# A change to a kernel

A Trainium2 kernel in raw Bass. Each change is traced through the code before it is run; then its result is given, and at the end why.

## The inputs

From the reference program:

~~~python
kernel_name = 'mk_conv_preact_d2_conv_nchw64_r2_425499'
~~~

The reference program's inputs, by name, type and shape:

~~~text
x: float32 [16, 32, 128, 128]
L0_conv_att_w1: float32 [17, 32]
L0_conv_bn_gamma: float32 [17]
L0_conv_bn_beta: float32 [17]
L0_conv_att_w2: float32 [4, 17]
L0_conv_weight: float32 [4, 32, 1, 3, 3]
L0_conv_conv1_w: float32 [32, 32]
L0_conv_conv1_b: float32 [32]
L1_conv_w_hidden: float32 [192, 32]
L1_conv_w_dw: float32 [192, 1, 3, 3]
L1_conv_norm_w: float32 [64]
L1_conv_norm_b: float32 [64]
L1_conv_w_out: float32 [32, 64]
~~~

## The kernel

This version passes the check below. Parts that the changes do not touch are left out, as marked.

~~~python
from contextlib import ExitStack
from itertools import islice
import numpy as np
import concourse.bass as bass
from concourse import mybir
EPS = 1e-5
TEMPERATURE = 30.0
X_SCALE = 256.0
TINY = 1e-30
TABLES = {"tables": (("identity", 128), ("inverse", 64), ("w_out", 64)),
          "weights": (("quarter_mean", 128), ("eye", 32), ("w1", 128), ("w2", 4), ("dyn_w", 36), ("conv1", 32),
                      ("conv1_b", 1), ("gamma", 1), ("beta", 1), ("hidden_qk", 32), ("dw_qk", 9), ("hidden_v", 32),
                      ("dw_v", 9), ("norm_w", 1), ("norm_b", 1))}
def constants():
    p = np.arange(128)
    same_channel = (p[:, None] % 32 == p[None, :] % 32).astype(np.float32)
    out = {"identity": np.eye(128, dtype=np.float32), "quarter_mean": same_channel / 4}
    out["eye"] = np.tile(np.eye(32, dtype=np.float32), (4, 1))
    u, v = np.meshgrid(np.arange(8), np.arange(8), indexing="ij")
    u, v = u.ravel(), v.ravel()
    spectra = np.zeros((9, 3, 64, 10, 10), np.float64)
    for dy in range(3):
# ... lines 23 to 29 left out
    row, tap = np.divmod(np.arange(72), 9)
# ... lines 31 to 33 left out
    out["inverse"] = (np.concatenate([np.cos(a) + np.sin(a), np.sin(a) - np.cos(a)]) / 64).astype(np.float32)
    return out
def build(nc, t, out):
    f32, f16 = mybir.dt.float32, mybir.dt.float16
    ALU, ACT, X_AXIS = mybir.AluOpType, mybir.ActivationFunctionType, mybir.AxisListType.X
    x = t["x"]
    NB, C, H, W = x.shape
    PIX = H * W
    Q = 4
    QPIX = PIX // Q
    NCH = QPIX // 512
    WP = W + 2
    HALF = H // 2 + 2
    BAND = H // Q + 2
    WIN = 100
    LAST = 2 * NB - 1
    def dram(name, shape, dt):
        return nc.dram_tensor(name, shape, dt, kind="Internal").ap()
# ... lines 52 to 54 left out
    with ctx:
        def sb(name, cols, dt=f32, rows=128):
            return ctx.enter_context(nc.sbuf_tensor(name, [rows, cols], dt))[:, :]
        banks = [ctx.enter_context(nc.psum_tensor(f"bank{i}", [128, 512], f32))[:, :] for i in range(8)]
        def semaphore(name):
            return ctx.enter_context(nc.semaphore(name))
        def positive(value):
            return not isinstance(value, int) or value > 0
        s_small_in = semaphore("small_in")
        s_x_in = [semaphore(f"x_in{s}") for s in range(3)]
        s_x2_out = [semaphore(f"x2_out{s}") for s in range(3)]
        s_pads_stored = semaphore("pads_stored")
        s_xn_out = semaphore("xn_out")
        s_transforms_in = semaphore("transforms_in")
        s_xs_in = [semaphore(f"xs_in{s}") for s in range(2)]
        s_res_in = semaphore("res_in")
        s_out_stored = semaphore("out_stored")
        s_x_edges = semaphore("x_edges")
        s_pads_zero = semaphore("pads_zero")
        s_pool_consts = semaphore("pool_consts")
        s_win_room = semaphore("win_room")
        s_prep = semaphore("prep")
        s_prep_qk = semaphore("prep_qk")
        s_prep_v = semaphore("prep_v")
        s_qk_t = semaphore("qk_t")
        s_v_t = semaphore("v_t")
        s_hidden_hi = semaphore("hidden_hi")
        s_v_hi = semaphore("v_hi")
        s_low_qk = semaphore("low_qk")
        s_low_parts = semaphore("low_parts")
        s_taps_mm = semaphore("taps_mm")
        s_taps = semaphore("taps")
        s_g_mm = semaphore("g_mm")
        s_g_ready = semaphore("g_ready")
        s_st = {k: semaphore(f"st{k}") for k in (1, 2)}
        s_mv = semaphore("mv")
        s_mean_mm = semaphore("mean_mm")
        s_dev = semaphore("dev")
        s_dev_sq = semaphore("dev_sq")
        s_varq = semaphore("varq")
        s_var_mm = semaphore("var_mm")
        s_ve = semaphore("ve")
        s_rstd = semaphore("rstd")
        s_neg_mean = semaphore("neg_mean")
        s_centred = semaphore("centred")
        s_halo_zero = semaphore("halo_zero")
        s_shift1 = semaphore("shift1")
        s_quarter_xn = semaphore("quarter_xn")
        s_pooled_mm = semaphore("pooled_mm")
        s_pooled = semaphore("pooled")
        s_hid_mm = semaphore("hid_mm")
        s_hid = semaphore("hid")
        s_hid_relu = semaphore("hid_relu")
        s_logit_mm = semaphore("logit_mm")
        s_neg_max = semaphore("neg_max")
        s_neg_max_t = semaphore("neg_max_t")
        s_gate_exp = semaphore("gate_exp")
        s_gate_den = semaphore("gate_den")
        s_gate = semaphore("gate")
        s_chan_scale = semaphore("chan_scale")
        s_exps = semaphore("exps")
        s_exp_inv = semaphore("exp_inv")
        s_att = semaphore("att")
        s_att_mm = semaphore("att_mm")
        s_att_all = semaphore("att_all")
        s_agg = semaphore("agg")
        s_taps_w = semaphore("taps_w")
        s_conv_w = semaphore("conv_w")
        s_conv_mm = semaphore("conv_mm")
        s_x2_ready = semaphore("x2_ready")
        s_scale2 = semaphore("scale2")
        s_shift2 = semaphore("shift2")
        s_xh_ready = semaphore("xh_ready")
        s_x2n_ready = semaphore("x2n_ready")
        s_xl_ready = semaphore("xl_ready")
        s_win_ready = semaphore("win_ready")
        s_hidden_mm = semaphore("hidden_mm")
        s_h_ready = semaphore("h_ready")
        s_q_mm = semaphore("q_mm")
        s_q_copied = semaphore("q_copied")
        s_k_mm = semaphore("k_mm")
        s_prod_ready = semaphore("prod_ready")
        s_inverse_mm = semaphore("inverse_mm")
        s_y_ready = semaphore("y_ready")
        s_part_sums = semaphore("part_sums")
        s_sums = semaphore("sums")
        s_neg_mu = semaphore("neg_mu")
        s_y_centred = semaphore("y_centred")
        s_squared = semaphore("squared")
        s_sq_sums = semaphore("sq_sums")
        s_var_eps = semaphore("var_eps")
        s_root = semaphore("root")
        s_y_norm = semaphore("y_norm")
        s_turned = semaphore("turned")
        s_t_copied = semaphore("t_copied")
        s_v_mm = semaphore("v_mm")
        s_gated = semaphore("gated")
        s_project_mm = semaphore("project_mm")
        s_res_done = semaphore("res_done")
        def at(ap, offset, *dims):
            return bass.AP(tensor=ap.tensor, offset=ap.offset + offset, ap=[ap.ap[0]] + [list(d) for d in dims])
        v_banks = [banks[5], banks[7], banks[3]]
        taps_banks = [banks[5], banks[6]]
        WORDS = 53200
        arena = sb("arena", WORDS)
        top = [0]
        def take(cols, dt=f32):
            words = cols if dt == f32 else (cols + 1) // 2
            a = arena[:, top[0]:top[0] + words]
            top[0] += words
            assert top[0] <= WORDS, top[0]
            return a if dt == f32 else a.bitcast(dt)
# ... lines 167 to 172 left out
        small = {}
# ... lines 174 to 179 left out
        tiny = {n: take(c) for n, c in (("v_scale", 1), ("v_shift", 1), ("part_sums", 64), ("neg_mu", 64),
                                        ("sq_sums", 16), ("var_eps", 16), ("rstd", 16))}
# ... lines 182 to 203 left out
        hwin = take(128 * 128)
        Y = take(64 * 64)
        q_sb = [take(512) for _ in range(4)]
        prod = [take(512) for _ in range(2)]
        squares = take(1024)
# ... lines 209 to 213 left out
        G_q = take(64 * 64)
        G_k = take(64 * 128)
        win = [take(1632, f16) for _ in range(2)]
        block = ctx.enter_context(nc.Block())
        def image(b):
            return b if 0 <= b < NB else None
        def psum_of(t, r):
            return banks[r] if t == 0 else banks[(4, 5, 6, 0)[r]]
        PIECES = ((0, 0), (0, 1), (0, 2), (0, 3), (1, 3), (1, 0), (1, 1), (1, 2))
# ... lines 223 to 315 left out
        def _(pool):
# ... lines 317 to 342 left out
            def roots(u):
                for p in range(8):
                    pool.wait_ge(s_var_eps, 8 * u + p + 1)
                    slot = slice(8 * (p % 2), 8 * (p % 2) + 8)
                    pool.tensor_tensor(tiny["rstd"][:, slot], tiny["var_eps"][:, slot], powers, ALU.pow).then_inc(s_root, 1)
                    pool.wait_ge(s_root, 8 * u + p + 1)
# ... lines 349 to 351 left out
        def _(pe):
# ... lines 353 to 390 left out
            TAPS = ((0, 1), (0, 0), (0, 2), (1, 0), (1, 2), (2, 0), (2, 2), (1, 1), (2, 1))
# ... lines 392 to 432 left out
            t_bank, f_bank, i_bank = banks[4], banks[6], banks[7]
            def hidden_group(u, g, ring):
                if g % 4 == 0:
                    pe.wait_ge(s_win_ready, 8 * u + g // 4 + 1)
                if g < 2 and positive(16 * u):
                    pe.wait_ge(s_q_copied, 16 * u)
                if ring == 4 and g == 1:
                    pe.wait_ge(s_x2_ready, NCH * NB)
                if positive(32 * u + g + 1 - ring):
                    pe.wait_ge(s_h_ready, 32 * u + g + 1 - ring)
                w = win[g // 4 % 2]
                for i in range(4):
                    first = (4 * (g % 4) + i) * WIN
                    for low, high in ((0, 64), (64, WIN)):
                        mm = pe.matmul(banks[g % ring][low:high, 128 * i:128 * i + 128], w[:, first + low:first + high], hidden_w,
                                       start=True, stop=True)
                mm.then_inc(s_hidden_mm, 1)
            def v_chunk(u, half, k, jr, groups, between):
                chunk = 2 * k + jr
                if chunk == 1:
                    pe.wait_ge(s_y_ready, 8 * (u + 1))
                if chunk > 2:
                    pe.wait_ge(s_gated, 8 * u + chunk - 2)
                for tap in range(9):
                    dy, dx = tap // 3, tap % 3
                    for s in range(2):
                        row = 8 * (2 * s + jr) + dy
                        mm = pe.matmul(v_banks[chunk % 3][64 * s:64 * s + 64, :], v_w[:, 64 * tap:64 * tap + 64],
                                       at(xs[half], row * WP + 32 * k + dx, [32 * WP, 2], [WP, 8], [1, 32]),
                                       start=tap == 0, stop=tap == 8)
                    if (tap + 1) * groups // 9 > tap * groups // 9:
                        between()
                mm.then_inc(s_v_mm, 1)
            def turn(u, k, jr):
                pe.wait_ge(s_y_norm, 8 * u + 2 * k + jr + 1)
                if k + jr > 0:
                    pe.wait_ge(s_t_copied, 8 * u + 2 * k + jr)
                for i in range(4):
                    tr = pe.transpose(t_bank[:, 128 * i:128 * i + 128],
                                      at(Y, 8 * k + 4 * jr + i, [32, 128]), ident)
                tr.then_inc(s_turned, 1)
            def project(u, k):
                if k > 0:
                    pe.wait_ge(s_res_done, 4 * u + k)
                for jr in range(2):
                    pe.wait_ge(s_gated, 8 * u + 2 * k + jr + 1)
                    mm = pe.matmul(f_bank[64 * jr:64 * jr + 64, :], small["w_out"], gated[jr], start=True, stop=True)
                mm.then_inc(s_project_mm, 1)
            def front(u, half, tail):
                groups = iter(range(32 if u is not None else 0))
                def hidden(n=1):
                    for g in islice(groups, n):
                        hidden_group(u, g, 4 if tail is None else 3)
                if tail is None:
                    hidden(8)
                    beside(NB, 5)
                    hidden(8)
                    beside(NB, 7)
                    hidden(16)
                    return
                v_half = 1 - half
                v_chunk(tail, v_half, 0, 0, 6, hidden)
                v_chunk(tail, v_half, 0, 1, 6, hidden)
                turn(tail, 0, 0)
                v_chunk(tail, v_half, 1, 0, 4, hidden)
                turn(tail, 0, 1)
                hidden(1)
                for k in range(1, 4):
                    v_chunk(tail, v_half, k, 1, 3, hidden)
                    project(tail, k - 1)
                    turn(tail, k, 0)
                    if k < 3:
                        v_chunk(tail, v_half, k + 1, 0, 3, hidden)
                    if k < 3 or u is None:
                        turn(tail, k, 1)
            def spectral(u, tail):
                def inverse(n):
                    pe.wait_ge(s_prod_ready, 16 * u + n + 1)
                    if n % 2 == 0:
                        if positive(8 * u + n // 2):
                            pe.wait_ge(s_y_ready, 8 * u + n // 2)
                    if n == 0 and tail is not None:
                        pe.wait_ge(s_gated, 8 * u)
                    for lam in range(2):
                        mm = pe.matmul(i_bank[64 * lam:64 * lam + 64, 256 * (n % 2):256 * (n % 2) + 256], small["inverse"],
                                       at(prod[n % 2], 64 * lam, [128, 4], [1, 64]), start=True, stop=True)
                    mm.then_inc(s_inverse_mm, 1)
                pe.wait_ge(s_h_ready, 32 * (u + 1))
                for n in range(16):
                    if positive(16 * u + n - 1):
                        pe.wait_ge(s_q_copied, 16 * u + n - 1)
                    for i in range(4):
                        ch = 4 * n + i
                        half = i % 2
                        mm = pe.matmul(banks[n % 2][64 * half:64 * half + 64, 128 * (i // 2):128 * (i // 2) + 128],
                                       G_q[0:WIN, 64 * ch:64 * ch + 64], hwin[0:WIN, 128 * ch:128 * ch + 128], start=True, stop=True)
                    mm.then_inc(s_q_mm, 1)
                    if n == 0 and tail is not None:
                        turn(tail, 3, 1)
                    if positive(16 * u + n - 1):
                        pe.wait_ge(s_prod_ready, 16 * u + n - 1)
                    for i in range(4):
                        ch = 4 * n + i
                        mm = pe.matmul(banks[2 + n % 2][:, 128 * i:128 * i + 128], G_k[0:WIN, 128 * ch:128 * ch + 128],
                                       hwin[0:WIN, 128 * (64 + ch):128 * (64 + ch) + 128], start=True, stop=True)
                    mm.then_inc(s_k_mm, 1)
                    if n == 1 and tail is not None:
                        project(tail, 3)
                    if n > 0:
                        inverse(n - 1)
                inverse(15)
            front(0, 0, None)
            spectral(0, None)
            with pe.Fori(0, NB - 1) as b:
                for half in (1, 0):
                    u = 2 * b + 2 - half
                    front(u, half, u - 1)
                    spectral(u, u - 1)
            front(LAST, 1, LAST - 1)
            spectral(LAST, LAST - 1)
# ... lines 553 to 555 left out
        def _(act):
# ... lines 557 to 563 left out
            def evacuate(b, k):
                if k == 0 and b > 2:
                    act.wait_ge(s_xl_ready, 4 * (b - 2))
                t, r = PIECES[k]
                act.wait_ge(s_conv_mm, NCH * b + (r + 1 if t == 0 else 8))
                act.activation(x2[b % 3][:, columns(k)], psum_of(t, r), ACT.Identity, bias=tiny[f"x2_bias{b % 2}"]).then_inc(s_x2_ready, 1)
# ... lines 570 to 580 left out
            def high(b, i):
                if b is not None:
                    rows = slice(16 * i, 16 * i + 16)
                    act.wait_ge(s_x2n_ready, 2 * b + 1 + i)
                    if b == 0:
                        act.wait_ge(s_pads_stored, 32)
                    if b > 0:
                        act.wait_ge(s_xn_out, 128 * b)
                    act.activation(xh.rearrange("p (h w) -> p h w", w=WP)[:, rows, 1:W + 1],
                                   x2[b % 3].rearrange("p (h w) -> p h w", w=W)[:, rows, :], ACT.Copy).then_inc(s_xh_ready, 1)
# ... lines 591 to 634 left out
            Y_sq = Y.rearrange("p (s c j) -> p s c j", s=2, j=32)
            def windows_out(u, g, ring):
                pr, k = g // 4, g % 4
                first = 64 * (pr // 4) + 32 * (pr // 2 % 2) + 8 * k + 4 * (pr % 2)
                act.wait_ge(s_hidden_mm, 32 * u + g + 1)
                act.activation(h_rows[0:WIN, :, first:first + 4],
                               banks[g % ring][0:WIN, :].rearrange("p (i c) -> p c i", i=4), ACT.Copy).then_inc(s_h_ready, 1)
            def square(u, p):
                act.wait_ge(s_y_centred, 8 * u + p + 1)
                if p > 1:
                    act.wait_ge(s_sq_sums, 8 * u + p - 1)
                act.activation(squares[:, 512 * (p % 2):512 * (p % 2) + 512].rearrange("p (s c j) -> p s c j", s=2, j=4),
                               Y_sq[:, :, :, 4 * p:4 * p + 4], ACT.Square).then_inc(s_squared, 1)
            def turned_out(u, k, jr):
                act.wait_ge(s_turned, 8 * u + 2 * k + jr + 1)
                if k > 0:
                    act.wait_ge(s_project_mm, 4 * u + k)
                for lam in range(2):
                    ins = act.activation(at(gated[jr], 256 * lam, [32, 8], [8, 4], [1, 8]),
                                         at(banks[4], 64 * lam, [8, 8], [128, 4], [1, 8]), ACT.Identity,
                                         bias=tiny["v_shift"], scale=tiny["v_scale"])
                ins.then_inc(s_t_copied, 1)
            def front(u, tail):
                groups = iter(range(32 if u is not None else 0))
                def some(n):
                    for g in islice(groups, n):
                        windows_out(u, g, 4 if tail is None else 3)
                if tail is None:
                    some(8)
                    high(NB - 2, 0)
                    high(NB - 2, 1)
                    some(8)
                    norm(NB - 1, 0)
                    norm(NB - 1, 1)
                    some(16)
                    high(NB - 1, 0)
                    high(NB - 1, 1)
                    act.wait_ge(s_xl_ready, 4 * NB)
                    return
                some(4)
                square(tail, 0)
                some(1)
                square(tail, 1)
                some(4)
                square(tail, 2)
                for p, groups_before in enumerate((3, 4, 4, 3, 3, 3, 3)):
                    some(groups_before)
                    turned_out(tail, p // 2, p % 2)
                    if p + 3 < 8:
                        square(tail, p + 3)
                if u is None:
                    turned_out(tail, 3, 1)
            def spectral(u, tail):
                if tail is not None:
                    turned_out(tail, 3, 1)
                for n in range(16):
                    if n % 2 == 1 and n >= 3:
                        inverse_out(u, n // 2 - 1)
                    act.wait_ge(s_q_mm, 16 * u + n + 1)
                    if positive(16 * u + n - 3):
                        act.wait_ge(s_prod_ready, 16 * u + n - 3)
                    for half in range(2):
                        src = banks[n % 2][64 * half:64 * half + 64, 0:256].rearrange("p (i j) -> p i j", i=2)
                        for to in range(2):
                            ins = act.activation(at(q_sb[n % 4][64 * to:64 * to + 64, :], 128 * half, [256, 2], [1, 128]), src, ACT.Copy)
                    ins.then_inc(s_q_copied, 1)
                inverse_out(u, 7)
            def inverse_out(u, e):
                act.wait_ge(s_inverse_mm, 16 * u + 2 * e + 2)
                act.activation(Y_out[:, 8 * e:8 * e + 8, :, :], banks[7].rearrange("p (c s j) -> p c s j", s=2, j=32),
                               ACT.Copy).then_inc(s_y_ready, 1)
# ... lines 706 to 717 left out
        def _(dve):
            T = tiny
# ... lines 720 to 758 left out
            dve.tensor_scalar(T["v_scale"], small["norm_w"], T["v_back"], None, ALU.mult)
            dve.tensor_scalar(T["v_shift"], small["norm_b"], T["v_back"], None, ALU.mult)
# ... lines 761 to 770 left out
            def first_stats(b, pieces):
                if b is not None:
                    dve.wait_ge(s_x_in[b % 3], 64 * (b // 3 + 1))
                    for k in pieces:
                        dve.bn_stats(st1[:, 6 * k:6 * k + 6], xq[b % 3][:, W + 512 * k:W + 512 * k + 512]).then_inc(s_st[1], 1)
# ... lines 776 to 780 left out
            def low(b, i):
                if b is not None:
                    dve.wait_ge(s_xh_ready, 2 * b + 1 + i // 2)
                    rows = slice(8 * i, 8 * i + 8)
                    padded = lambda a: a.rearrange("p (h w) -> p h w", w=WP)[:, rows, 1:W + 1]
                    dve.tensor_tensor(padded(xl), x2[b % 3].rearrange("p (h w) -> p h w", w=W)[:, rows, :], padded(xh),
                                      ALU.subtract).then_inc(s_xl_ready, 1)
# ... lines 788 to 901 left out
            sq4 = [squares[:, 512 * i:512 * i + 512].rearrange("p (s c j) -> p s c j", s=2, j=4) for i in range(2)]
            by_chan = lambda a: a.rearrange("p s c j -> p s j c")
            over = lambda a: a.rearrange("p (s j) -> p s j", s=2).unsqueeze(2).broadcast_to([128, 2, 64, 4])
            pair = lambda a: a.rearrange("p (s j) -> p s j", s=2)
            def window(u, half, r, b=None):
                if positive(32 * u + 4 * (r - 1)):
                    dve.wait_ge(s_hidden_mm, 32 * u + 4 * (r - 1))
                if r == 0:
                    dve.wait_ge(s_xs_in[half], 64 * (b + 1))
                dve.tensor_copy(win[r % 2][:, 0:16 * WIN].rearrange("p (j y x) -> p j y x", y=10, x=10),
                                     at(xs[half], 8 * r * WP, [8, 16], [WP, 10], [1, 10])).then_inc(s_win_ready, 1)
            def channel_sums(u, i):
                dve.wait_ge(s_y_ready, 8 * u + 2 * i + 2)
                part = T["neg_mu"] if i == 0 else T["part_sums"]
                dve.tensor_reduce(pair(part), by_chan(Y4[:, :, 16 * i:16 * i + 16, :]), X_AXIS, ALU.add).then_inc(s_part_sums, 1)
                dve.wait_ge(s_part_sums, 4 * u + i + 1)
                if i > 0:
                    dve.tensor_tensor(T["neg_mu"], T["neg_mu"], T["part_sums"], ALU.add).then_inc(s_sums, 1)
                    dve.wait_ge(s_sums, 3 * u + i)
            def negative_mean(u):
                channel_sums(u, 3)
                dve.tensor_scalar(T["neg_mu"], T["neg_mu"], -1.0 / 64, None, ALU.mult).then_inc(s_neg_mu, 1)
                dve.wait_ge(s_neg_mu, u + 1)
            def centre(u, p):
                piece = Y4[:, :, :, 4 * p:4 * p + 4]
                neg_mu = pair(T["neg_mu"])[:, :, 4 * p:4 * p + 4].unsqueeze(2).broadcast_to([128, 2, 64, 4])
                dve.tensor_tensor(piece, piece, neg_mu, ALU.add).then_inc(s_y_centred, 1)
            def variance(u, p):
                dve.wait_ge(s_squared, 8 * u + p + 1)
                slot = slice(8 * (p % 2), 8 * (p % 2) + 8)
                dve.tensor_reduce(pair(T["sq_sums"][:, slot]), by_chan(sq4[p % 2]), X_AXIS, ALU.add).then_inc(s_sq_sums, 1)
                dve.wait_ge(s_sq_sums, 8 * u + p + 1)
                dve.tensor_scalar(T["var_eps"][:, slot], T["sq_sums"][:, slot], 1.0 / 64, EPS, ALU.mult, ALU.add).then_inc(s_var_eps, 1)
            def scale(u, p):
                piece = Y4[:, :, :, 4 * p:4 * p + 4]
                dve.wait_ge(s_root, 8 * u + p + 1)
                dve.wait_ge(s_y_centred, 8 * u + p + 1)
                slot = slice(8 * (p % 2), 8 * (p % 2) + 8)
                dve.tensor_tensor(piece, piece, over(T["rstd"][:, slot]), ALU.mult).then_inc(s_y_norm, 1)
            def gate(u, k, jr):
                dve.wait_ge(s_t_copied, 8 * u + 2 * k + jr + 1)
                dve.wait_ge(s_v_mm, 8 * u + 2 * k + jr + 1)
                dve.tensor_tensor(gated[jr], gated[jr], v_banks[(2 * k + jr) % 3], ALU.mult).then_inc(s_gated, 1)
            def residual(u, k):
                dve.wait_ge(s_project_mm, 4 * u + k + 1)
                if k == 0:
                    dve.wait_ge(s_res_in, 64 * (u + 1))
                piece = at(res, 32 * k, [1024, 2], [W, 8], [1, 32])
                dve.tensor_tensor(piece, banks[6].rearrange("p (l r w) -> p l r w", l=2, r=8), piece, ALU.add).then_inc(s_res_done, 1)
            def front(u, half, tail):
                rows = iter(range(2, 8) if u is not None else ())
                def windows(n=1):
                    for r in islice(rows, n):
                        window(u, half, r)
                if tail is None:
                    second_stats(NB - 1, range(4, NCH))
                    aggregate(NB + 2, NB - 1, None)
                    windows(2)
                    quarter_variance(NB + 2, None)
                    low(NB - 2, 0)
                    low(NB - 2, 1)
                    variance_eps(NB + 2)
                    shifts(NB + 2, NB - 1, None)
                    low(NB - 2, 2)
                    low(NB - 2, 3)
                    windows(4)
                    for i in range(4):
                        low(NB - 1, i)
                    return
                negative_mean(tail)
                centre(tail, 0)
                centre(tail, 1)
                windows()
                variance(tail, 0)
                centre(tail, 2)
                windows()
                variance(tail, 1)
                scale(tail, 0)
                for p in range(8):
                    if p + 3 < 8:
                        centre(tail, p + 3)
                    if p + 2 < 8:
                        variance(tail, p + 2)
                    if p + 1 < 8:
                        scale(tail, p + 1)
                    if p in (0, 1, 2, 4):
                        windows()
                    if p < 7 or u is None:
                        gate(tail, p // 2, p % 2)
                    if p in (2, 4, 6):
                        residual(tail, p // 2 - 1)
            def spectral(u, tail, nxt):
                if tail is not None:
                    gate(tail, 3, 1)
                for n in range(16):
                    dve.wait_ge(s_q_copied, 16 * u + n + 1)
                    dve.wait_ge(s_k_mm, 16 * u + n + 1)
                    if positive(16 * u + n - 1):
                        dve.wait_ge(s_inverse_mm, 16 * u + n - 1)
                    dve.tensor_tensor(prod[n % 2], banks[2 + n % 2], q_sb[n % 4], ALU.mult).then_inc(s_prod_ready, 1)
                    if n == 1 and tail is not None:
                        residual(tail, 3)
                    if nxt is not None and n in (8, 11):
                        window(nxt[0], nxt[1], (n - 8) // 3, nxt[2])
                    if n in (5, 9, 13):
                        channel_sums(u, (n - 5) // 4)
# ... lines 1008 to 1011 left out
            spectral(0, None, (1, 1, 0))
# ... lines 1013 to 1021 left out
def kernel(**inputs):
# ... lines 1023 to 1025 left out
    def padded(v, rows):
        return np.pad(v, ((0, rows - v.shape[0]), (0, 0)))
    def column(v):
        return v.reshape(-1, 1)
    hidden, dw = a["L1_conv_w_hidden"], a["L1_conv_w_dw"].reshape(192, 9)
    w_out = a["L1_conv_w_out"].T
    zero = np.zeros_like(w_out)
    dyn = a["L0_conv_weight"].reshape(4, 32, 3, 3)
    arrays = {
# ... lines 1035 to 1037 left out
        "dyn_w": np.tile(dyn.transpose(1, 0, 2, 3).reshape(32, 36), (4, 1)),
        "conv1": np.tile(a["L0_conv_conv1_w"].T, (4, 1)),
        "conv1_b": np.tile(column(a["L0_conv_conv1_b"]), (4, 1)),
# ... lines 1041 to 1043 left out
        "hidden_v": np.tile(hidden[128:], (2, 1)), "dw_v": np.tile(dw[128:], (2, 1)),
        "norm_w": np.tile(column(a["L1_conv_norm_w"]), (2, 1)), "norm_b": np.tile(column(a["L1_conv_norm_b"]), (2, 1)),
# ... lines 1046 to 1052 left out
    t = {n: nc.dram_tensor(f"{n}_in", v.shape, mybir.dt.from_np(v.dtype), kind="ExternalInput").ap() for n, v in arrays.items()}
    out = nc.dram_tensor("out", a["x"].shape, mybir.dt.float32, kind="ExternalOutput").ap()
# ... lines 1055 to 1058 left out
~~~

## The check

Each version is built for the chip and then run in the instruction-level simulator with its race detector on. The run must end, and the outputs must be finite and agree with the reference within bounds. A version can fail by a data race, a semaphore race, a deadlock, NaN or inf, wrong values, a read of memory that it has not written, or a refusal by the build. The simulator fills memory that was never written with NaN and refuses most reads of bytes that still belong to an earlier tile.

## Change 1, to the kernel above

~~~diff
--- before.py
+++ after.py
@@ -7,7 +7,7 @@
 TEMPERATURE = 30.0
 X_SCALE = 256.0
 TINY = 1e-30
-TABLES = {"tables": (("identity", 128), ("inverse", 64), ("w_out", 64)),
+TABLES = {"tables": (("identity", 128), ("inverse", 128), ("w_out", 64)),
           "weights": (("quarter_mean", 128), ("eye", 32), ("w1", 128), ("w2", 4), ("dyn_w", 36), ("conv1", 32),
                       ("conv1_b", 1), ("gamma", 1), ("beta", 1), ("hidden_qk", 32), ("dw_qk", 9), ("hidden_v", 32),
                       ("dw_v", 9), ("norm_w", 1), ("norm_b", 1))}
@@ -31,7 +31,8 @@
     out["tap_rows"] = np.pad((tap == np.arange(9)[:, None]).astype(np.float32), ((0, 0), (0, 56)))
     out["row_mask"] = np.pad(np.repeat(row[:, None] == np.arange(8), 64, axis=1), ((0, 24), (0, 0))).astype(np.float32)
     a = 2 * np.pi * ((u[:, None] * u[None, :] + v[:, None] * v[None, :]) % 8) / 8
-    out["inverse"] = (np.concatenate([np.cos(a) + np.sin(a), np.sin(a) - np.cos(a)]) / 64).astype(np.float32)
+    both = np.concatenate([np.cos(a) + np.sin(a), np.sin(a) - np.cos(a)], axis=1) / 64
+    out["inverse"] = np.tile(both, (2, 1)).astype(np.float32)
     return out
 def build(nc, t, out):
     f32, f16 = mybir.dt.float32, mybir.dt.float16
@@ -136,12 +137,9 @@
         s_prod_ready = semaphore("prod_ready")
         s_inverse_mm = semaphore("inverse_mm")
         s_y_ready = semaphore("y_ready")
-        s_part_sums = semaphore("part_sums")
-        s_sums = semaphore("sums")
-        s_neg_mu = semaphore("neg_mu")
+        s_pixel_stats = semaphore("pixel_stats")
+        s_pixel_mean = semaphore("pixel_mean")
         s_y_centred = semaphore("y_centred")
-        s_squared = semaphore("squared")
-        s_sq_sums = semaphore("sq_sums")
         s_var_eps = semaphore("var_eps")
         s_root = semaphore("root")
         s_y_norm = semaphore("y_norm")
@@ -153,7 +151,9 @@
         s_res_done = semaphore("res_done")
         def at(ap, offset, *dims):
             return bass.AP(tensor=ap.tensor, offset=ap.offset + offset, ap=[ap.ap[0]] + [list(d) for d in dims])
-        v_banks = [banks[5], banks[7], banks[3]]
+        v_banks = [banks[3], banks[5], banks[7]]
+        k_banks = [banks[2], banks[3], banks[4]]
+        i_banks = [banks[5], banks[7]]
         taps_banks = [banks[5], banks[6]]
         WORDS = 53200
         arena = sb("arena", WORDS)
@@ -177,8 +177,7 @@
         v_w = take(9 * 64, f16)
         dw_t = take(128)
         powers = take(8)
-        tiny = {n: take(c) for n, c in (("v_scale", 1), ("v_shift", 1), ("part_sums", 64), ("neg_mu", 64),
-                                        ("sq_sums", 16), ("var_eps", 16), ("rstd", 16))}
+        tiny = {n: take(c) for n, c in (("v_scale", 1), ("v_shift", 1), ("pixel_stats", 96), ("pixel_mean", 32), ("var_eps", 32), ("rstd", 32))}
         phases = top[0]
         xq = [take(BAND * W) for _ in range(3)]
         x2_1, x2_2, x2_0 = [take(QPIX) for _ in range(3)]
@@ -203,9 +202,8 @@
         top[0] = phases
         hwin = take(128 * 128)
         Y = take(64 * 64)
-        q_sb = [take(512) for _ in range(4)]
-        prod = [take(512) for _ in range(2)]
-        squares = take(1024)
+        q_sb = [take(512) for _ in range(2)]
+        prod = [take(1024) for _ in range(4)]
         gated = [take(512) for _ in range(2)]
         res = take(2048)
         xs_1, xs_0 = [take(HALF * WP, f16) for _ in range(2)]
@@ -343,7 +341,7 @@
             def roots(u):
                 for p in range(8):
                     pool.wait_ge(s_var_eps, 8 * u + p + 1)
-                    slot = slice(8 * (p % 2), 8 * (p % 2) + 8)
+                    slot = slice(8 * (p % 4), 8 * (p % 4) + 8)
                     pool.tensor_tensor(tiny["rstd"][:, slot], tiny["var_eps"][:, slot], powers, ALU.pow).then_inc(s_root, 1)
                     pool.wait_ge(s_root, 8 * u + p + 1)
             with pool.Fori(0, 2 * NB) as u:
@@ -430,12 +428,12 @@
                 if b < 0:
                     pe.wait_ge(s_g_ready, 24)
             pe.wait_ge(s_x2_ready, NCH * (NB - 1) + 5)
-            t_bank, f_bank, i_bank = banks[4], banks[6], banks[7]
+            t_bank, f_bank = banks[4], banks[6]
             def hidden_group(u, g, ring):
                 if g % 4 == 0:
                     pe.wait_ge(s_win_ready, 8 * u + g // 4 + 1)
-                if g < 2 and positive(16 * u):
-                    pe.wait_ge(s_q_copied, 16 * u)
+                if g < 2 and positive(8 * u):
+                    pe.wait_ge(s_q_copied, 8 * u)
                 if ring == 4 and g == 1:
                     pe.wait_ge(s_x2_ready, NCH * NB)
                 if positive(32 * u + g + 1 - ring):
@@ -447,13 +445,17 @@
                         mm = pe.matmul(banks[g % ring][low:high, 128 * i:128 * i + 128], w[:, first + low:first + high], hidden_w,
                                        start=True, stop=True)
                 mm.then_inc(s_hidden_mm, 1)
-            def v_chunk(u, half, k, jr, groups, between):
+            def v_chunk(u, half, k, jr, groups, between, before_last=None):
                 chunk = 2 * k + jr
-                if chunk == 1:
-                    pe.wait_ge(s_y_ready, 8 * (u + 1))
+                if chunk == 0:
+                    pe.wait_ge(s_prod_ready, 16 * u + 14)
+                if chunk in (1, 2):
+                    pe.wait_ge(s_y_ready, 8 * (u + 1) - 2 + chunk)
                 if chunk > 2:
                     pe.wait_ge(s_gated, 8 * u + chunk - 2)
                 for tap in range(9):
+                    if tap == 8 and before_last is not None:
+                        before_last()
                     dy, dx = tap // 3, tap % 3
                     for s in range(2):
                         row = 8 * (2 * s + jr) + dy
@@ -491,65 +493,86 @@
                     hidden(16)
                     return
                 v_half = 1 - half
-                v_chunk(tail, v_half, 0, 0, 6, hidden)
-                v_chunk(tail, v_half, 0, 1, 6, hidden)
-                turn(tail, 0, 0)
-                v_chunk(tail, v_half, 1, 0, 4, hidden)
-                turn(tail, 0, 1)
-                hidden(1)
-                for k in range(1, 4):
-                    v_chunk(tail, v_half, k, 1, 3, hidden)
-                    project(tail, k - 1)
+                hidden(2)
+                for k in range(4):
+                    v_chunk(tail, v_half, k, 1, (4, 5, 4, 3)[k], hidden)
+                    if k > 0:
+                        project(tail, k - 1)
                     turn(tail, k, 0)
                     if k < 3:
-                        v_chunk(tail, v_half, k + 1, 0, 3, hidden)
+                        v_chunk(tail, v_half, k + 1, 0, (5, 5, 4)[k], hidden)
                     if k < 3 or u is None:
                         turn(tail, k, 1)
-            def spectral(u, tail):
-                def inverse(n):
-                    pe.wait_ge(s_prod_ready, 16 * u + n + 1)
-                    if n % 2 == 0:
-                        if positive(8 * u + n // 2):
-                            pe.wait_ge(s_y_ready, 8 * u + n // 2)
-                    if n == 0 and tail is not None:
+            def spectral(u, half, tail):
+                def q_octet(m):
+                    if positive(8 * u + m - 1):
+                        pe.wait_ge(s_q_copied, 8 * u + m - 1)
+                    for pair in range(4):
+                        for par in range(2):
+                            ch = 8 * m + 2 * pair + par
+                            mm = pe.matmul(banks[m % 2][64 * par:64 * par + 64, 128 * pair:128 * pair + 128],
+                                           G_q[0:WIN, 64 * ch:64 * ch + 64], hwin[0:WIN, 128 * ch:128 * ch + 128], start=True, stop=True)
+                    mm.then_inc(s_q_mm, 1)
+                def k_quad(n, octet=None):
+                    if positive(16 * u + n - 2):
+                        pe.wait_ge(s_prod_ready, 16 * u + n - 2)
+                    if n == 1 and tail is not None:
+                        pe.wait_ge(s_gated, 8 * u - 1)
+                    if n == 2 and tail is not None:
+                        pe.wait_ge(s_t_copied, 8 * u)
+                    for pair in range(2):
+                        for part in range(2):
+                            if octet is not None and pair == 1 and part == 1:
+                                inverse_inputs(octet)
+                            for par in range(2):
+                                ch = 4 * n + 2 * pair + par
+                                mm = pe.matmul(k_banks[n % 3][64 * par:64 * par + 64, 256 * part + 128 * pair:256 * part + 128 * pair + 128],
+                                               G_k[0:WIN, 128 * ch + 64 * part:128 * ch + 64 * part + 64],
+                                               hwin[0:WIN, 128 * (64 + ch):128 * (64 + ch) + 128], start=True, stop=True)
+                    mm.then_inc(s_k_mm, 1)
+                def inverse_inputs(m):
+                    pe.wait_ge(s_prod_ready, 16 * u + 2 * m + 2)
+                    if positive(8 * u + m - 1):
+                        pe.wait_ge(s_y_ready, 8 * u + m - 1)
+                    if m == 1 and tail is not None:
                         pe.wait_ge(s_gated, 8 * u)
-                    for lam in range(2):
-                        mm = pe.matmul(i_bank[64 * lam:64 * lam + 64, 256 * (n % 2):256 * (n % 2) + 256], small["inverse"],
-                                       at(prod[n % 2], 64 * lam, [128, 4], [1, 64]), start=True, stop=True)
+                def inverse_octet(m):
+                    for part in range(2):
+                        for par in range(2):
+                            for lam in range(2):
+                                mm = pe.matmul(i_banks[par][64 * lam:64 * lam + 64, 256 * (m % 2):256 * (m % 2) + 256],
+                                               small["inverse"][64 * par:64 * par + 64, 64 * part:64 * part + 64],
+                                               at(prod[m % 4][64 * par:64 * par + 64, :], 256 * part + 64 * lam, [512, 2], [128, 2], [1, 64]),
+                                               start=part == 0, stop=part == 1)
                     mm.then_inc(s_inverse_mm, 1)
                 pe.wait_ge(s_h_ready, 32 * (u + 1))
-                for n in range(16):
-                    if positive(16 * u + n - 1):
-                        pe.wait_ge(s_q_copied, 16 * u + n - 1)
-                    for i in range(4):
-                        ch = 4 * n + i
-                        half = i % 2
-                        mm = pe.matmul(banks[n % 2][64 * half:64 * half + 64, 128 * (i // 2):128 * (i // 2) + 128],
-                                       G_q[0:WIN, 64 * ch:64 * ch + 64], hwin[0:WIN, 128 * ch:128 * ch + 128], start=True, stop=True)
-                    mm.then_inc(s_q_mm, 1)
-                    if n == 0 and tail is not None:
-                        turn(tail, 3, 1)
-                    if positive(16 * u + n - 1):
-                        pe.wait_ge(s_prod_ready, 16 * u + n - 1)
-                    for i in range(4):
-                        ch = 4 * n + i
-                        mm = pe.matmul(banks[2 + n % 2][:, 128 * i:128 * i + 128], G_k[0:WIN, 128 * ch:128 * ch + 128],
-                                       hwin[0:WIN, 128 * (64 + ch):128 * (64 + ch) + 128], start=True, stop=True)
-                    mm.then_inc(s_k_mm, 1)
-                    if n == 1 and tail is not None:
+                q_octet(0)
+                if tail is not None:
+                    turn(tail, 3, 1)
+                for m in range(8):
+                    if m < 7:
+                        q_octet(m + 1)
+                    if m in (2, 4, 6):
+                        k_quad(2 * m, m - 1)
+                        inverse_octet(m - 2)
+                        inverse_octet(m - 1)
+                    else:
+                        k_quad(2 * m)
+                    k_quad(2 * m + 1)
+                    if m == 0 and tail is not None:
                         project(tail, 3)
-                    if n > 0:
-                        inverse(n - 1)
-                inverse(15)
+                v_chunk(u, half, 0, 0, 0, None, lambda: inverse_inputs(7))
+                inverse_octet(6)
+                inverse_octet(7)
             front(0, 0, None)
-            spectral(0, None)
+            spectral(0, 0, None)
             with pe.Fori(0, NB - 1) as b:
                 for half in (1, 0):
                     u = 2 * b + 2 - half
                     front(u, half, u - 1)
-                    spectral(u, u - 1)
+                    spectral(u, half, u - 1)
             front(LAST, 1, LAST - 1)
-            spectral(LAST, LAST - 1)
+            spectral(LAST, 1, LAST - 1)
             front(None, 0, LAST)
             project(LAST, 3)
         @block.scalar
@@ -632,19 +655,12 @@
                         evacuate(here, k)
             h_rows = hwin.rearrange("p (c j) -> p c j", j=128)
             Y_out = Y.rearrange("p (s c j) -> p c s j", s=2, j=32)
-            Y_sq = Y.rearrange("p (s c j) -> p s c j", s=2, j=32)
             def windows_out(u, g, ring):
                 pr, k = g // 4, g % 4
                 first = 64 * (pr // 4) + 32 * (pr // 2 % 2) + 8 * k + 4 * (pr % 2)
                 act.wait_ge(s_hidden_mm, 32 * u + g + 1)
                 act.activation(h_rows[0:WIN, :, first:first + 4],
                                banks[g % ring][0:WIN, :].rearrange("p (i c) -> p c i", i=4), ACT.Copy).then_inc(s_h_ready, 1)
-            def square(u, p):
-                act.wait_ge(s_y_centred, 8 * u + p + 1)
-                if p > 1:
-                    act.wait_ge(s_sq_sums, 8 * u + p - 1)
-                act.activation(squares[:, 512 * (p % 2):512 * (p % 2) + 512].rearrange("p (s c j) -> p s c j", s=2, j=4),
-                               Y_sq[:, :, :, 4 * p:4 * p + 4], ACT.Square).then_inc(s_squared, 1)
             def turned_out(u, k, jr):
                 act.wait_ge(s_turned, 8 * u + 2 * k + jr + 1)
                 if k > 0:
@@ -671,38 +687,27 @@
                     high(NB - 1, 1)
                     act.wait_ge(s_xl_ready, 4 * NB)
                     return
-                some(4)
-                square(tail, 0)
-                some(1)
-                square(tail, 1)
-                some(4)
-                square(tail, 2)
-                for p, groups_before in enumerate((3, 4, 4, 3, 3, 3, 3)):
+                for p, groups_before in enumerate((6, 5, 5, 5, 4, 4, 3)):
                     some(groups_before)
                     turned_out(tail, p // 2, p % 2)
-                    if p + 3 < 8:
-                        square(tail, p + 3)
                 if u is None:
                     turned_out(tail, 3, 1)
             def spectral(u, tail):
                 if tail is not None:
                     turned_out(tail, 3, 1)
-                for n in range(16):
-                    if n % 2 == 1 and n >= 3:
-                        inverse_out(u, n // 2 - 1)
-                    act.wait_ge(s_q_mm, 16 * u + n + 1)
-                    if positive(16 * u + n - 3):
-                        act.wait_ge(s_prod_ready, 16 * u + n - 3)
-                    for half in range(2):
-                        src = banks[n % 2][64 * half:64 * half + 64, 0:256].rearrange("p (i j) -> p i j", i=2)
-                        for to in range(2):
-                            ins = act.activation(at(q_sb[n % 4][64 * to:64 * to + 64, :], 128 * half, [256, 2], [1, 128]), src, ACT.Copy)
-                    ins.then_inc(s_q_copied, 1)
-                inverse_out(u, 7)
+                for m in range(8):
+                    act.wait_ge(s_q_mm, 8 * u + m + 1)
+                    if positive(16 * u + 2 * m - 2):
+                        act.wait_ge(s_prod_ready, 16 * u + 2 * m - 2)
+                    act.activation(q_sb[m % 2], banks[m % 2], ACT.Copy).then_inc(s_q_copied, 1)
+                    if m % 2 == 1 and m >= 3:
+                        inverse_out(u, m // 2 - 1)
+                inverse_out(u, 3)
             def inverse_out(u, e):
-                act.wait_ge(s_inverse_mm, 16 * u + 2 * e + 2)
-                act.activation(Y_out[:, 8 * e:8 * e + 8, :, :], banks[7].rearrange("p (c s j) -> p c s j", s=2, j=32),
-                               ACT.Copy).then_inc(s_y_ready, 1)
+                act.wait_ge(s_inverse_mm, 8 * u + 2 * e + 2)
+                for par in range(2):
+                    act.activation(Y_out[:, 16 * e + par:16 * e + 16:2, :, :],
+                                   i_banks[par].rearrange("p (c s j) -> p c s j", s=2, j=32), ACT.Copy).then_inc(s_y_ready, 1)
             front(0, None)
             spectral(0, None)
             act.wait_ge(s_xn_out, 128 * NB)
@@ -899,10 +904,7 @@
                 weights(after)
                 first_stats(later, range(3, NCH))
             Y4 = Y.rearrange("p (s c j) -> p s c j", s=2, j=32)
-            sq4 = [squares[:, 512 * i:512 * i + 512].rearrange("p (s c j) -> p s c j", s=2, j=4) for i in range(2)]
-            by_chan = lambda a: a.rearrange("p s c j -> p s j c")
             over = lambda a: a.rearrange("p (s j) -> p s j", s=2).unsqueeze(2).broadcast_to([128, 2, 64, 4])
-            pair = lambda a: a.rearrange("p (s j) -> p s j", s=2)
             def window(u, half, r, b=None):
                 if positive(32 * u + 4 * (r - 1)):
                     dve.wait_ge(s_hidden_mm, 32 * u + 4 * (r - 1))
@@ -910,33 +912,29 @@
                     dve.wait_ge(s_xs_in[half], 64 * (b + 1))
                 dve.tensor_copy(win[r % 2][:, 0:16 * WIN].rearrange("p (j y x) -> p j y x", y=10, x=10),
                                      at(xs[half], 8 * r * WP, [8, 16], [WP, 10], [1, 10])).then_inc(s_win_ready, 1)
-            def channel_sums(u, i):
-                dve.wait_ge(s_y_ready, 8 * u + 2 * i + 2)
-                part = T["neg_mu"] if i == 0 else T["part_sums"]
-                dve.tensor_reduce(pair(part), by_chan(Y4[:, :, 16 * i:16 * i + 16, :]), X_AXIS, ALU.add).then_inc(s_part_sums, 1)
-                dve.wait_ge(s_part_sums, 4 * u + i + 1)
-                if i > 0:
-                    dve.tensor_tensor(T["neg_mu"], T["neg_mu"], T["part_sums"], ALU.add).then_inc(s_sums, 1)
-                    dve.wait_ge(s_sums, 3 * u + i)
-            def negative_mean(u):
-                channel_sums(u, 3)
-                dve.tensor_scalar(T["neg_mu"], T["neg_mu"], -1.0 / 64, None, ALU.mult).then_inc(s_neg_mu, 1)
-                dve.wait_ge(s_neg_mu, u + 1)
+            def pixel_stats(u, p):
+                if p == 0:
+                    dve.wait_ge(s_y_ready, 8 * (u + 1))
+                for s in range(2):
+                    for j in range(0, 4, 2):
+                        first = 24 * (p % 4) + 12 * s + 3 * j
+                        ins = dve.bn_stats(T["pixel_stats"][:, first:first + 6], at(Y, 2048 * s + 4 * p + j, [32, 64], [1, 2]))
+                ins.then_inc(s_pixel_stats, 1)
+            def variance(u, p):
+                dve.wait_ge(s_pixel_stats, 8 * u + p + 1)
+                slot = slice(8 * (p % 4), 8 * (p % 4) + 8)
+                dve.tensor_scalar(T["var_eps"][:, slot], at(T["pixel_stats"], 24 * (p % 4) + 2, [3, 8]), 1.0 / 64, EPS, ALU.mult,
+                                  ALU.add).then_inc(s_var_eps, 1)
+                dve.tensor_copy(T["pixel_mean"][:, slot], at(T["pixel_stats"], 24 * (p % 4) + 1, [3, 8])).then_inc(s_pixel_mean, 1)
             def centre(u, p):
                 piece = Y4[:, :, :, 4 * p:4 * p + 4]
-                neg_mu = pair(T["neg_mu"])[:, :, 4 * p:4 * p + 4].unsqueeze(2).broadcast_to([128, 2, 64, 4])
-                dve.tensor_tensor(piece, piece, neg_mu, ALU.add).then_inc(s_y_centred, 1)
-            def variance(u, p):
-                dve.wait_ge(s_squared, 8 * u + p + 1)
-                slot = slice(8 * (p % 2), 8 * (p % 2) + 8)
-                dve.tensor_reduce(pair(T["sq_sums"][:, slot]), by_chan(sq4[p % 2]), X_AXIS, ALU.add).then_inc(s_sq_sums, 1)
-                dve.wait_ge(s_sq_sums, 8 * u + p + 1)
-                dve.tensor_scalar(T["var_eps"][:, slot], T["sq_sums"][:, slot], 1.0 / 64, EPS, ALU.mult, ALU.add).then_inc(s_var_eps, 1)
+                dve.wait_ge(s_pixel_mean, 8 * u + p + 1)
+                dve.tensor_tensor(piece, piece, over(T["pixel_mean"][:, 8 * (p % 4):8 * (p % 4) + 8]), ALU.subtract).then_inc(s_y_centred, 1)
             def scale(u, p):
                 piece = Y4[:, :, :, 4 * p:4 * p + 4]
                 dve.wait_ge(s_root, 8 * u + p + 1)
                 dve.wait_ge(s_y_centred, 8 * u + p + 1)
-                slot = slice(8 * (p % 2), 8 * (p % 2) + 8)
+                slot = slice(8 * (p % 4), 8 * (p % 4) + 8)
                 dve.tensor_tensor(piece, piece, over(T["rstd"][:, slot]), ALU.mult).then_inc(s_y_norm, 1)
             def gate(u, k, jr):
                 dve.wait_ge(s_t_copied, 8 * u + 2 * k + jr + 1)
@@ -968,47 +966,51 @@
                     for i in range(4):
                         low(NB - 1, i)
                     return
-                negative_mean(tail)
-                centre(tail, 0)
+                for p in range(3):
+                    pixel_stats(tail, p)
+                    variance(tail, p)
+                    if p == 1:
+                        centre(tail, 0)
+                scale(tail, 0)
+                windows()
                 centre(tail, 1)
+                scale(tail, 1)
                 windows()
-                variance(tail, 0)
-                centre(tail, 2)
-                windows()
-                variance(tail, 1)
-                scale(tail, 0)
                 for p in range(8):
-                    if p + 3 < 8:
-                        centre(tail, p + 3)
-                    if p + 2 < 8:
-                        variance(tail, p + 2)
-                    if p + 1 < 8:
-                        scale(tail, p + 1)
-                    if p in (0, 1, 2, 4):
-                        windows()
+                    if p < 5:
+                        pixel_stats(tail, p + 3)
+                        variance(tail, p + 3)
                     if p < 7 or u is None:
                         gate(tail, p // 2, p % 2)
+                    if p < 6:
+                        centre(tail, p + 2)
+                        scale(tail, p + 2)
                     if p in (2, 4, 6):
                         residual(tail, p // 2 - 1)
+                    if p > 0:
+                        windows()
             def spectral(u, tail, nxt):
                 if tail is not None:
                     gate(tail, 3, 1)
                 for n in range(16):
-                    dve.wait_ge(s_q_copied, 16 * u + n + 1)
+                    m, second = n // 2, n % 2
+                    dve.wait_ge(s_q_copied, 8 * u + m + 1)
                     dve.wait_ge(s_k_mm, 16 * u + n + 1)
-                    if positive(16 * u + n - 1):
-                        dve.wait_ge(s_inverse_mm, 16 * u + n - 1)
-                    dve.tensor_tensor(prod[n % 2], banks[2 + n % 2], q_sb[n % 4], ALU.mult).then_inc(s_prod_ready, 1)
+                    if positive(8 * u + m - 3):
+                        dve.wait_ge(s_inverse_mm, 8 * u + m - 3)
+                    parts = lambda a: a.rearrange("p (part x) -> p part x", part=2)
+                    dve.tensor_tensor(parts(prod[m % 4][:, 512 * second:512 * second + 512]), parts(k_banks[n % 3]),
+                                      q_sb[m % 2][:, 256 * second:256 * second + 256].unsqueeze(1).broadcast_to([128, 2, 256]),
+                                      ALU.mult).then_inc(s_prod_ready, 1)
                     if n == 1 and tail is not None:
                         residual(tail, 3)
                     if nxt is not None and n in (8, 11):
                         window(nxt[0], nxt[1], (n - 8) // 3, nxt[2])
-                    if n in (5, 9, 13):
-                        channel_sums(u, (n - 5) // 4)
             dve.wait_ge(s_win_room, 2)
             window(0, 0, 0, 0)
             window(0, 0, 1, 0)
             front(0, 0, None)
+            dve.wait_ge(s_xn_out, 128 * NB)
             spectral(0, None, (1, 1, 0))
             with dve.Fori(0, NB - 1) as b:
                 for half in (1, 0):
~~~

### Trace

1. Hunks in order.
- `TABLES` and `constants`: `inverse` goes from [128, 64] to [128, 128].
- Semaphores: the sums/squares chain gives way to `s_pixel_stats` and `s_pixel_mean`.
- Banks: `v_banks` 3,5,7; `k_banks` 2,3,4; `i_banks` 5,7.
- `tiny`: new stats buffers. Arena: `q_sb` 2x512, `prod` 4x1024, no `squares`.
- Pool `roots`: slots become p % 4.
- PE: `hidden_group` counts by 8; `v_chunk` gets new waits and `before_last`; `front` is reordered; `spectral` works in octets and quads, and chunk 0 moves into it.
- ACT: `square` removed, new `spectral` and `inverse_out`.
- DVE: `bn_stats` statistics, new `prod` product, and a wait on `s_xn_out` before the first spectral.

2. Space. `NCH` is 8 by `PIECES`, so QPIX=4096 and H=W=128. After `phases`: 16384+4096+1024+4096+1024+2048+8580=37252 words; G 4096+8192 and `win` 1632 give 51172. Visible items before it: tables 320, weights 447, `v_w` 288, `dw_t` 128, `powers` 8, `tiny` 194 = 1385. Sum 52557 words, 210228 bytes of 212800; 643 words (2572 bytes) remain for the omitted takes. Those takes are left out, so this stays a residual risk, not a finding.

3. Does the inverse still compute the same sum? Old: K=128, the rows stacking two parts. New: `inverse[64*par.., 64*part..]` holds part 0 in columns 0-63 and part 1 in 64-127, tiled over both row halves. K=64 per part, with `start=part == 0, stop=part == 1`. Between the two parts of (par, lam), starts go to the other bank or the other 64 partitions. By the Trainium skill's PSUM page, a start clears bits over the bank times the written quadrants, so neither clears this group's bits. Octet 1's start clears bits over octet 0's finished columns, and data stays. The sum is kept.

4. Channel order. Q: ch=8m+2*pair4+par at column 128*pair4, partitions 64*par. K: ch=4n+2*pair+par at column 256*part+128*pair. With n=2m+second, the Q slice 256*second is pair4=2*second+pair, the same channel. The moving pattern `[512, 2], [128, 2], [1, 64]` walks second, pair, pixels; output index 4*(m%2)+2*second+pair is channel 16e+par+2*index, which is `16 * e + par:16 * e + 16:2`. For e=3, par=1: 49 to 63, eight channels. It matches.

5. Row tiles: par 0 and par 1 are different row tiles, which the skill's PSUM page forbids in one bank at once. They go to banks 5 and 7 by `i_banks[par]`; closed.

6. K banks. `k_quad(n)` waits for 16u+n-2 products, so product n-3, the same bank, is done. n=0: bank 2 was last used by hidden groups, covered by `s_h_ready`. n=1: bank 3 held chunk 6, covered by gated 8u-1. n=2: bank 4 held the last turn, covered by t_copied 8u. At u=0 there is no tail; could an earlier phase still use bank 4, 5 or 7? ACT's last `some(16)` follows `norm(NB - 1, ...)`, and PE waits for all 32 h_ready; group 1 also waits for all x2_ready. Bodies `beside`, `quarter_variance` and `norm` are left out; printed order closes the visible part.

7. Inverse banks. `inverse_inputs(1)` waits prod 16u+4, y_ready 8u, gated 8u: the whole prior readout and chunk 7. `inverse_inputs(3)`: prod 8, y_ready +2 from `inverse_out(0)` at ACT m=3. `inverse_inputs(5)`: 12 and +4. `inverse_inputs(7)`: 16 and +6 from `inverse_out(2)`, which needs inverse_mm +6, posted at PE m=6. All producers come earlier.

8. Spectral cycle? DVE n=8 waits inverse_mm 8u+1, posted at PE m=2; n=14 waits 8u+4, posted at m=4. ACT m=5 waits q_mm +6, issued at PE m=4, and prod +8; PE's `q_octet(7)` waits q_copied +6, given before `inverse_out(1)` blocks. `q_sb[m % 2]` waits prod 2m-2, exactly octet m-2. `prod[m % 4]` waits m-3, exactly octet m-4. No cycle.

9. Chunk 0 in `spectral`: bank 3 was last read by product 13, count 14, the number waited. Chunk 1 (bank 5) waits y_ready 8(u+1)-1, ACT's par 0 copy; chunk 2 (bank 7) waits the full count. Chunk 3 waits gated +1, chunk 0's reader. Hidden group 2 on bank 2 follows chunk 1's wait, which implies product 15 done. The halves: `spectral(u, half, ...)` uses u's own half, and `front` uses `1 - half` for the tail; LAST passes 1. `v_w`'s writer is in omitted lines.

10. Front counts. PE: 2+4=6, then 5,5,5,4,4,3 = 32. ACT: 6,5,5,5,4,4,3 = 32, turns at the same points. Windows: two before the loop, then p=1..4 give rows 4..7. Group 8 needs row 2, placed after `scale(0)`; turn 0 needs only y_norm 1. Group 20 needs row 5 at p=2, whose gate needs t_copied 3, available after group 15. Group 28 needs row 7 at p=4, whose gate needs turn (2,0) after group 24. `project(2)` needs res_done 2, from p=4. It advances. With u None the last turn and gate run in front.

11. Statistics. The stream `[32, 64], [1, 2]` alternates two pixels over 64 channels. `bn_stats` is read as (count, mean, count times variance) for even then odd elements; offsets 1 and 2 with step 3 give eight pixels in s,j order, and 1/64 turns the third into variance. The Trainium skill does not state this layout or whether a two-level input is accepted; this is the riskiest semantic point. Maximum index 24*3+12+6+6=96, in bounds.

12. Slots. Read-after-write waits: `variance` on s_pixel_stats, `centre` on s_pixel_mean, `scale` on root and y_centred. `variance(p+3)` overwrites var_eps of p-1, whose root was waited by an earlier `scale(p-1)`; pool writes rstd only after that new var_eps, later in DVE order than the scale read. Mean slot p-1 was read by an earlier `centre`, whose y_centred count was waited by an earlier `scale(p-1)`. Centres and scales cover 0..7.

13. Aliases. `prod` spans 21504-25600 relative to `phases`, over x2_0 and past 25344, where later phase-one buffers may begin. `low` waited for ACT's reads of x2, and `dve.wait_ge(s_xn_out, 128 * NB)` covers outgoing stores; that wait needs nothing from the coming spectral. Y is overwritten only after inverse_mm, which follows the last turn on PE. `gated` reuse keeps project_mm waits.

14. Forecast: no printed access fails. The riskiest new access is chunk 0 writing bank 3 early, closed by `pe.wait_ge(s_prod_ready, 16 * u + 14)`. Residual doubt is arena space and `bn_stats` on a two-level pattern. A pass is expected.

Verdict before the run: it passes the check (chance of passing: 84 in 100).

### Result

The version passed the check. It also gave the right result on a Trainium2 chip.

## Why change 1 passed

A near version failed with a data race:

~~~text
RaceCondition: Single-core race (core 0)
WRITE(arena) without proper synchronization with prior op READ(arena) that updates xn_out to 1936, but this WRITE only waited on xn_out >= 1920. The prior op is SDMA packets on HWDGE queue of SP (qSPDynamicHW) engines 0,1,2,3,4,5,6,7,8,9,10,11,12,13,14,15 (#259 on engine 0).
Prior Instruction I-360 :  SP DMACopy wait:S[xl_ready]>=64 out=[dt.float16@xn_d_set+16224130:[[16900, 32], [4160, 4], [1, 1040]]] in=[dt.float16@arena_set+52692:[[106400, 32], [1040, 4], [1, 1040]]] queue=qSPDynamicHW mode=Copy oob_is_err=True cce_op=AluOpType.bypass single_packet=False ant_dge_precooked=True  update:S[xn_out]+=16
[cut]
~~~

From that version to this one:

~~~diff
--- before.py
+++ after.py
@@ -1011,4 +1011,5 @@
             window(0, 0, 1, 0)
             front(0, 0, None)
+            dve.wait_ge(s_xn_out, 128 * NB)
             spectral(0, None, (1, 1, 0))
             with dve.Fori(0, NB - 1) as b:
~~~

The place most easily broken is the arena layout. `prod = [take(1024) for _ in range(4)]` makes `prod` 4096 words instead of 1024. It now ends 25600 words past `phases`, beyond the 25344 words of `xq` and `x2`. The old `prod` and `squares` ended at 24576. Only `gated` crossed 25344 there. ACT writes `gated` only after its own `act.wait_ge(s_xn_out, 128 * NB)`.

The near version differs by DVE's `dve.wait_ge(s_xn_out, 128 * NB)`. Its I-360 waits for 64 `xl_ready` (4 x 16 images) and reads from float16 element 52692, word 26346, for 2080 words. If that buffer directly follows `x2`, `phases` is 1002 and `prod[3]` covers words 25578 to 26602. The last 256 words overlap. The unnamed WRITE is then likely DVE's product at n = 7, which writes the second half of `prod[3]`.

That product inherits only 1920 = 128 x 15, likely through ACT's `high(NB - 1, ...)` and `xh_ready`. The store raises `xn_out` to 1936. The added wait demands 2048, all stores. It cannot block them: I-360 needs only `xl_ready`, and DVE finishes those `low` calls before the wait. The rule comes from the message: an engine's write over a DMA's source must be ordered after that DMA's completion, here by a wait for its full count.

The trace in hindsight. Step 13 decided it: `prod` reaches past 25344 and DVE's `s_xn_out` wait covers the stores there.

Step 2 is false in "Visible items before it: ... weights 447 ... = 1385". The message's word 26346 would then lie inside `x2_0`, which is not float16. The printed items without the weights give 938, and the likely `phases` is 1002.

Step 14 ranks the early chunk 0 as the riskiest access. The near run shows that `prod` over the stored buffer was the critical one.

Step 13's end of x2 stores, which have their own `s_x2_out`, and step 6's earlier bank use rested on left-out lines. Step 11 guessed the `bn_stats` layout. The result settles that layout and the arena space.

To carry over. When a buffer in a reused arena grows, recompute which earlier-phase buffers it now overlaps. For each engine that writes it, check for a wait on the full completion count of the DMAs still reading there, its own or one it inherits through another engine's increment; another engine's wait placed after its own work does not cover it.
